# Split completion count for the expert-slot scatters, and filler matmuls on the tensor engine before the expert loop

A Trainium2 kernel in raw Bass, reviewed for correctness before it was run.

## The reference

~~~python
import numpy as np
import jax
import jax.numpy as jnp
def _softmax(x, axis=-1):
    return jax.nn.softmax(x, axis=axis)
def _gelu(x):
    return jax.nn.gelu(x, approximate=True)
def _silu(x):
    return jax.nn.silu(x)
def _sigmoid(x):
    return jax.nn.sigmoid(x)
def _layernorm(x, axis=-1, eps=1e-05):
    m = jnp.mean(x, axis=axis, keepdims=True)
    v = jnp.var(x, axis=axis, keepdims=True)
    return (x - m) / jnp.sqrt(v + eps)
def _scatter_add(tgt, idx, src, axis=0):
    return tgt.at[idx].add(src)
def _segment_sum(src, seg, n):
    return jax.ops.segment_sum(src, seg, n)
kernel_name = 'mk_conv_attn_hybrid_d2_conv_nhwc256_r4_64897f'
def setup_inputs(seed: int=0):
    np.random.seed(seed)
    _w = jnp.asarray
    def _rec_inputs():
        import jax
        import jax.numpy as jnp
        _gk = jax.random.key(seed)
        x = 7.22e-05 + 1 * jax.random.normal(jax.random.fold_in(_gk, 1), (8, 16, 16, 64), jnp.float32)
        return x
    x = _rec_inputs()
    def _L0_conv_setup():
        import jax, jax.numpy as jnp
        import numpy as np
        N, H, W, C = (8, 16, 16, 64)
        GC = 8
        G = C // GC
        K = 3
        KK = K * K
        DK = 3
        def _dcnv4(x, dw_w, dw_b, om_w, om_b, vp_w, vp_b, op_w):
            n, h, w, c = x.shape
            xdw = jax.lax.conv_general_dilated(x, dw_w, window_strides=(1, 1), padding='SAME', dimension_numbers=('NHWC', 'HWIO', 'NHWC'), feature_group_count=c) + dw_b
            om = (xdw @ om_w + om_b).reshape(n, h, w, G, KK * 3)
            offset = om[..., :2 * KK].reshape(n, h, w, G, KK, 2)
            mask = om[..., 2 * KK:]
            value = (x @ vp_w + vp_b).reshape(n, h, w, G, GC)
            kg = (jnp.arange(K) - (K - 1) // 2).astype(jnp.float32)
            ky = jnp.repeat(kg, K)
            kx = jnp.tile(kg, K)
            base_y = jnp.arange(h, dtype=jnp.float32).reshape(1, h, 1, 1, 1)
            base_x = jnp.arange(w, dtype=jnp.float32).reshape(1, 1, w, 1, 1)
            py = base_y + ky + offset[..., 1]
            px = base_x + kx + offset[..., 0]
            y0 = jnp.floor(py)
            x0 = jnp.floor(px)
            ty = py - y0
            tx = px - x0
            n_idx = jnp.arange(n).reshape(n, 1, 1, 1, 1)
            g_idx = jnp.arange(G).reshape(1, 1, 1, G, 1)
            def gather(yi, xi):
                valid = (yi >= 0) & (yi <= h - 1) & (xi >= 0) & (xi <= w - 1)
                yc = jnp.clip(yi, 0, h - 1).astype(jnp.int32)
                xc = jnp.clip(xi, 0, w - 1).astype(jnp.int32)
                v = value[n_idx, yc, xc, g_idx]
                return v * valid[..., None].astype(value.dtype)
            v00 = gather(y0, x0)
            v01 = gather(y0, x0 + 1)
            v10 = gather(y0 + 1, x0)
            v11 = gather(y0 + 1, x0 + 1)
            sampled = ((1 - ty) * (1 - tx))[..., None] * v00 + ((1 - ty) * tx)[..., None] * v01 + (ty * (1 - tx))[..., None] * v10 + (ty * tx)[..., None] * v11
            out = jnp.einsum('nhwgkc,nhwgk->nhwgc', sampled, mask).reshape(n, h, w, c)
            return out @ op_w
        key = jax.random.key(seed)
        ks = jax.random.split(key, 6)
        s = 0.02
        return {'x': jax.random.normal(ks[0], (N, H, W, C), jnp.float32), 'dw_w': jax.random.normal(ks[1], (DK, DK, 1, C), jnp.float32) * s, 'dw_b': jnp.zeros((C,), jnp.float32), 'om_w': jax.random.normal(ks[2], (C, G * KK * 3), jnp.float32) * s, 'om_b': jnp.zeros((G * KK * 3,), jnp.float32), 'vp_w': jax.random.normal(ks[3], (C, C), jnp.float32) * s, 'vp_b': jnp.zeros((C,), jnp.float32), 'op_w': jax.random.normal(ks[4], (C, C), jnp.float32) * s}
    _L0_conv_all = _L0_conv_setup()
    _L0_conv_in = {k: v for k, v in _L0_conv_all.items() if k in ('dw_w', 'dw_b', 'om_w', 'om_b', 'vp_w', 'vp_b', 'op_w')}
    del _L0_conv_all
    def _L1_attn_setup():
        import jax, jax.numpy as jnp
        import numpy as np
        B, N, F = (4, 1024, 64)
        key = jax.random.key(seed)
        ks = jax.random.split(key, 7)
        s = 1.0 / np.sqrt(F)
        return {'x': jax.random.normal(ks[0], (B, N, F), dtype=jnp.float32), 'Wq': jax.random.normal(ks[1], (F, F), dtype=jnp.float32) * s, 'bq': jnp.zeros((F,), dtype=jnp.float32), 'Wk': jax.random.normal(ks[2], (F, F), dtype=jnp.float32) * s, 'bk': jnp.zeros((F,), dtype=jnp.float32), 'Wv': jax.random.normal(ks[3], (F, F), dtype=jnp.float32) * s, 'bv': jnp.zeros((F,), dtype=jnp.float32)}
    _L1_attn_all = _L1_attn_setup()
    _L1_attn_in = {k: v for k, v in _L1_attn_all.items() if k in ('Wq', 'bq', 'Wk', 'bk', 'Wv', 'bv')}
    del _L1_attn_all
    def _L1_ffn_setup():
        import jax, jax.numpy as jnp
        import numpy as np
        D_MODEL = 64
        N_EXPERTS = 16
        HIDDEN = 128
        SCALE = 0.02
        key = jax.random.key(seed)
        ks = jax.random.split(key, 5)
        x = jax.random.normal(ks[0], (4, 2048, D_MODEL), dtype=jnp.float32)
        gate_w = jax.random.normal(ks[1], (D_MODEL, N_EXPERTS), dtype=jnp.float32) * SCALE
        gate_b = jnp.zeros((N_EXPERTS,), dtype=jnp.float32)
        w1 = jax.random.normal(ks[2], (N_EXPERTS, D_MODEL, HIDDEN), dtype=jnp.float32) * SCALE
        w2 = jax.random.normal(ks[3], (N_EXPERTS, D_MODEL, HIDDEN), dtype=jnp.float32) * SCALE
        w3 = jax.random.normal(ks[4], (N_EXPERTS, HIDDEN, D_MODEL), dtype=jnp.float32) * SCALE
        return {'x': x, 'gate_w': gate_w, 'gate_b': gate_b, 'w1': w1, 'w2': w2, 'w3': w3}
    _L1_ffn_all = _L1_ffn_setup()
    _L1_ffn_in = {k: v for k, v in _L1_ffn_all.items() if k in ('gate_w', 'gate_b', 'w1', 'w2', 'w3')}
    del _L1_ffn_all
    return {'x': x, 'L0_conv_dw_w': _L0_conv_in['dw_w'], 'L0_conv_dw_b': _L0_conv_in['dw_b'], 'L0_conv_om_w': _L0_conv_in['om_w'], 'L0_conv_om_b': _L0_conv_in['om_b'], 'L0_conv_vp_w': _L0_conv_in['vp_w'], 'L0_conv_vp_b': _L0_conv_in['vp_b'], 'L0_conv_op_w': _L0_conv_in['op_w'], 'L1_attn_Wq': _L1_attn_in['Wq'], 'L1_attn_bq': _L1_attn_in['bq'], 'L1_attn_Wk': _L1_attn_in['Wk'], 'L1_attn_bk': _L1_attn_in['bk'], 'L1_attn_Wv': _L1_attn_in['Wv'], 'L1_attn_bv': _L1_attn_in['bv'], 'L1_ffn_gate_w': _L1_ffn_in['gate_w'], 'L1_ffn_gate_b': _L1_ffn_in['gate_b'], 'L1_ffn_w1': _L1_ffn_in['w1'], 'L1_ffn_w2': _L1_ffn_in['w2'], 'L1_ffn_w3': _L1_ffn_in['w3']}
def reference(x, L0_conv_dw_w, L0_conv_dw_b, L0_conv_om_w, L0_conv_om_b, L0_conv_vp_w, L0_conv_vp_b, L0_conv_op_w, L1_attn_Wq, L1_attn_bq, L1_attn_Wk, L1_attn_bk, L1_attn_Wv, L1_attn_bv, L1_ffn_gate_w, L1_ffn_gate_b, L1_ffn_w1, L1_ffn_w2, L1_ffn_w3):
    import jax
    import jax.numpy as jnp
    def _L0_conv_ref(x, dw_w, dw_b, om_w, om_b, vp_w, vp_b, op_w):
        import jax, jax.numpy as jnp
        import numpy as np
        N, H, W, C = (8, 16, 16, 64)
        GC = 8
        G = C // GC
        K = 3
        KK = K * K
        DK = 3
        def _dcnv4(x, dw_w, dw_b, om_w, om_b, vp_w, vp_b, op_w):
            n, h, w, c = x.shape
            xdw = jax.lax.conv_general_dilated(x, dw_w, window_strides=(1, 1), padding='SAME', dimension_numbers=('NHWC', 'HWIO', 'NHWC'), feature_group_count=c) + dw_b
            om = (xdw @ om_w + om_b).reshape(n, h, w, G, KK * 3)
            offset = om[..., :2 * KK].reshape(n, h, w, G, KK, 2)
            mask = om[..., 2 * KK:]
            value = (x @ vp_w + vp_b).reshape(n, h, w, G, GC)
            kg = (jnp.arange(K) - (K - 1) // 2).astype(jnp.float32)
            ky = jnp.repeat(kg, K)
            kx = jnp.tile(kg, K)
            base_y = jnp.arange(h, dtype=jnp.float32).reshape(1, h, 1, 1, 1)
            base_x = jnp.arange(w, dtype=jnp.float32).reshape(1, 1, w, 1, 1)
            py = base_y + ky + offset[..., 1]
            px = base_x + kx + offset[..., 0]
            y0 = jnp.floor(py)
            x0 = jnp.floor(px)
            ty = py - y0
            tx = px - x0
            n_idx = jnp.arange(n).reshape(n, 1, 1, 1, 1)
            g_idx = jnp.arange(G).reshape(1, 1, 1, G, 1)
            def gather(yi, xi):
                valid = (yi >= 0) & (yi <= h - 1) & (xi >= 0) & (xi <= w - 1)
                yc = jnp.clip(yi, 0, h - 1).astype(jnp.int32)
                xc = jnp.clip(xi, 0, w - 1).astype(jnp.int32)
                v = value[n_idx, yc, xc, g_idx]
                return v * valid[..., None].astype(value.dtype)
            v00 = gather(y0, x0)
            v01 = gather(y0, x0 + 1)
            v10 = gather(y0 + 1, x0)
            v11 = gather(y0 + 1, x0 + 1)
            sampled = ((1 - ty) * (1 - tx))[..., None] * v00 + ((1 - ty) * tx)[..., None] * v01 + (ty * (1 - tx))[..., None] * v10 + (ty * tx)[..., None] * v11
            out = jnp.einsum('nhwgkc,nhwgk->nhwgc', sampled, mask).reshape(n, h, w, c)
            return out @ op_w
        return _dcnv4(x, dw_w, dw_b, om_w, om_b, vp_w, vp_b, op_w)
    def _L1_attn_ref(x, Wq, bq, Wk, bk, Wv, bv):
        import jax, jax.numpy as jnp
        import numpy as np
        B, N, F = (4, 1024, 64)
        q = jnp.einsum('bnf,gf->bng', x, Wq) + bq
        k = jnp.einsum('bnf,gf->bng', x, Wk) + bk
        v = jnp.einsum('bnf,gf->bng', x, Wv) + bv
        scale = jnp.sqrt(jnp.asarray(F, dtype=jnp.float32))
        scores = jnp.einsum('bnd,bmd->bnm', q, k) / scale
        weights = jax.nn.softmax(scores, axis=-1)
        return jnp.einsum('bnm,bmd->bnd', weights, v)
    def _L1_ffn_ref(x, gate_w, gate_b, w1, w2, w3):
        import jax, jax.numpy as jnp
        import numpy as np
        D_MODEL = 64
        N_EXPERTS = 16
        HIDDEN = 128
        SCALE = 0.02
        n_experts = w1.shape[0]
        logits = jnp.einsum('bsd,de->bse', x, gate_w) + gate_b
        probs = jax.nn.softmax(logits, axis=-1)
        top_probs, top_idx = jax.lax.top_k(probs, 2)
        top_probs = top_probs / jnp.sum(top_probs, axis=-1, keepdims=True)
        dispatch = jnp.sum(jax.nn.one_hot(top_idx, n_experts, dtype=x.dtype) * top_probs[..., None], axis=-2)
        h1 = jnp.einsum('bsd,edh->bseh', x, w1)
        h2 = jnp.einsum('bsd,edh->bseh', x, w2)
        hidden = jax.nn.silu(h1) * h2
        expert_out = jnp.einsum('bseh,eho->bseo', hidden, w3)
        return jnp.einsum('bseo,bse->bso', expert_out, dispatch)
    def _gn(v, G=32, eps=1e-05):
        B_, H_, W_, C_ = v.shape
        g = v.reshape(B_, H_, W_, G, C_ // G)
        m = jnp.mean(g, axis=(1, 2, 4), keepdims=True)
        s = jnp.var(g, axis=(1, 2, 4), keepdims=True)
        return ((g - m) / jnp.sqrt(s + eps)).reshape(v.shape)
    def _ln_c(v, eps=1e-06):
        m = jnp.mean(v, axis=-1, keepdims=True)
        s = jnp.var(v, axis=-1, keepdims=True)
        return (v - m) / jnp.sqrt(s + eps)
    def _ln_t(v, eps=1e-05):
        m = jnp.mean(v, axis=-1, keepdims=True)
        s = jnp.var(v, axis=-1, keepdims=True)
        return (v - m) / jnp.sqrt(s + eps)
    def _to_tokens(v):
        B_, H_, W_, C_ = v.shape
        return v.reshape(B_, H_ * W_, C_)
    def _from_tokens(t, like):
        return t.reshape(like.shape)
    x = x + _L0_conv_ref(_gn(x), L0_conv_dw_w, L0_conv_dw_b, L0_conv_om_w, L0_conv_om_b, L0_conv_vp_w, L0_conv_vp_b, L0_conv_op_w)
    t = _to_tokens(x)
    t = t + _L1_attn_ref(_ln_t(t), L1_attn_Wq, L1_attn_bq, L1_attn_Wk, L1_attn_bk, L1_attn_Wv, L1_attn_bv)
    t = t + _L1_ffn_ref(_ln_t(t), L1_ffn_gate_w, L1_ffn_gate_b, L1_ffn_w1, L1_ffn_w2, L1_ffn_w3)
    x = _from_tokens(t, x)
    return x
_drawn_inputs = setup_inputs
def setup_inputs(seed=0):
    import zlib
    import numpy as np
    out = dict(_drawn_inputs(seed))
    spreads = {'L0_conv_dw_b': (0.0, 0.8),
     'L0_conv_om_b': (0.0, 0.8),
     'L0_conv_vp_b': (0.0, 0.8),
     'L1_attn_bq': (0.0, 0.538),
     'L1_attn_bk': (0.0, 0.8),
     'L1_attn_bv': (0.0, 0.1),
     'L1_ffn_gate_b': (0.0, 0.8)}
    factors = {'L0_conv_dw_w': 8.0,
     'L0_conv_om_w': 8.0,
     'L0_conv_vp_w': 8.0,
     'L0_conv_op_w': 7.552,
     'L1_ffn_gate_w': 8.0,
     'L1_ffn_w1': 8.0,
     'L1_ffn_w2': 8.0,
     'L1_ffn_w3': 8.0}
    for name, (base, spread) in spreads.items():
        noise = np.random.default_rng([zlib.crc32(name.encode()), seed]).standard_normal(out[name].shape)
        drawn = base * np.exp(spread * noise) if base else spread * noise
        out[name] = jnp.asarray(drawn.astype(out[name].dtype))
    for name, factor in factors.items():
        out[name] = (out[name] * factor).astype(out[name].dtype)
    return out
~~~

## The kernel before

This version passed the check below.

Parts that the change does not touch are left out, as marked.

~~~python
from contextlib import ExitStack
import concourse.bass as bass
from concourse import mybir
F32 = mybir.dt.float32
F32R = mybir.dt.float32r
BF16 = mybir.dt.bfloat16
I32 = mybir.dt.int32
U32 = mybir.dt.uint32
ALU = mybir.AluOpType
ACT = mybir.ActivationFunctionType
AX_X = mybir.AxisListType.X
P = 128
IMAGES, H, W, C = 8, 16, 16, 64
PIX = H * W
TT = IMAGES * PIX // P
TPI = PIX // P
GROUPS = 8
GC = C // GROUPS
TAPS = 9
OFFSETS = 2 * TAPS
OMJ = 3 * TAPS
DUO = 2
DUOS = GROUPS // DUO
QUADS = 4
SLABS = IMAGES // 2
SELS = 9
ROWS = 120
BANK = 512
PAIRS = (TAPS + 1) // 2
BATCHES = TAPS
WPI = 2 * BATCHES
TRING, PROD, LAG = 3, 4, 1
EXPERTS, HIDDEN = 16, 128
SCALE = float(C) ** -0.5
GN_EPS, LN_EPS = 1e-5, 1e-5
COUPLES = IMAGES // 2
CAP = IMAGES * PIX
DEAD = EXPERTS * CAP
ROW = C + 2
STEPS = (2 * CAP - EXPERTS) // P + EXPERTS
BLANK = 16 * ROW
BLANKS = 9
# ... lines 43 to 49 left out
KEEP = {"pair": P, "fold": 2 * 32, "rows": DUO, "vp_w": 2 * C, "vp_bias": 2 * DUO * GC, "op_w": C, "dw": TAPS,
        "dw_bias": 1, "om_b": QUADS, "kernel_at": QUADS}
START = {"om_w": QUADS * P, "sel": SELS * P, "grid": QUADS * PIX}
KEEP_COLS, START_COLS = sum(KEEP.values()), sum(START.values())
# ... lines 54 to 59 left out
def conv_stage(nc, d, t_tok, pack, pack_in, slots, blank_in):
    with ExitStack() as ctx:
        def sb(name, shape, dt=F32, where=ctx):
            return where.enter_context(nc.sbuf_tensor(name, shape, dt))
        def sem(name):
            return ctx.enter_context(nc.semaphore(name))
# ... lines 66 to 110 left out
        ps_t = [ctx.enter_context(nc.psum_tensor(f"ps_t{i}", [P, 2, BANK], F32)) for i in range(TRING)]
        ps_d = ctx.enter_context(nc.psum_tensor("ps_d", [P, BANK], F32))
        ps_m = ctx.enter_context(nc.psum_tensor("ps_m", [P, BANK], F32))
# ... lines 114 to 152 left out
        Y, X, M = 0, 1, 2
        REPS = [(Y, 0), (M, 0), (Y, 1), (M, 1), (X, 0), (Y, 2), (M, 2), (Y, 3), (M, 3), (Y, 4), (M, 4),
                (X, 1), (X, 2), (X, 3)]
        JOBS = [("om", 0), ("om", 1), ("v", 0)] + [("rep", r) for r in range(len(REPS))]
        JOBS.insert(2 * LAG + 1, ("out", 0))
        RESIDUAL_AT = 2 * LAG + 1
        TAPS_AT = (4, 5, 7, 8, 10, 11, 13, 14, 16)
        XV_AT = 6
        FIRST = [(Y, 0), (M, 0), (X, 0), (Y, 1), (M, 1), (X, 1), (Y, 2),
                 (M, 2), (X, 2), (Y, 3), (M, 3), (X, 3), (M, 4), (Y, 4)]
        BY_ACT = [job for job in FIRST if job[0] == Y or job == (X, 3)]
        BY_DVE = [job for job in FIRST if job not in BY_ACT]
        TURNED = 2
        FIRST_B = PAIRS - TURNED
# ... lines 167 to 175 left out
        @block.sync
        def _(sp):
            sp.dma_start(x_turned[:, :, :, :].rearrange("p s y x -> p (s y x)"), d["x_turned"]).then_inc(x_in, 16)
            sp.dma_start(keep[:, :], d["keep"]).then_inc(keep_in, 16)
            sp.dma_start(start[:, :], d["start"]).then_inc(start_in, 16)
            sp.dma_start(t_tok[:, :, :], xview).then_inc(tokens_in, 16)
            sp.dma_start(pack[:, :], d["attention"]).then_inc(pack_in, 16)
            def blank_slots(first, last):
                view = slots[0:DEAD, :].rearrange("(p r) c -> p (r c)", p=P).rearrange("p (j a b) -> p j a b", a=2, b=BLANK)
                for j in range(first, last):
                    sp.dma_start(view[:, j, :, :], spread(blank[:, :], 1, 2)).then_inc(blank_in, 16)
            def fill(n, par):
                used = count(sp, WPI * (n - 1))
                if positive(used):
                    sp.wait_ge(weighted, used)
                for k in range(PAIRS):
                    sp.wait_ge(a_done, PAIRS * n + k + 1)
                    for m in range(DUOS):
                        src = a[32 * m:32 * m + 32, pair_taps(k), :]
                        sp.dma_start(a_rep[par][:, m, pair_taps(k), :],
                                     src.unsqueeze(1).broadcast_to([32, 4, src.shape[1], PIX]))\
                          .then_inc(a_filled[k][m // 2], 16)
            sp.wait_ge(blanked, 1)
            blank_slots(0, 3)
            fill(0, 0)
            blank_slots(3, 5)
            fill(1, 1)
            blank_slots(5, 8)
            sp.dma_start(slots[DEAD:DEAD + P, :], blank[:, 0:ROW]).then_inc(blank_in, 16)
            with sp.Fori(1, IMAGES // 2) as it:
                for par in range(2):
                    fill(2 * it + par, par)
# ... lines 208 to 623 left out
            image(IMAGES - 2, 0, None, None, True)
            image(IMAGES - 1, 1, None, None, False)
            residual(IMAGES - 1)
        @block.gpsimd
        def _(pool):
            pool.memset(minus_half[:, :], -0.5).then_inc(zeroed, 1)
            pool.memset(xpad[:, :, :, :], 0.0).then_inc(zeroed, 1)
            pool.memset(blank[:, :], 1.0).then_inc(blanked, 1)
            pool.wait_ge(zeroed, 2)
            pool.wait_ge(gn_steps, 5)
            pool.tensor_tensor(grstd[:, :], gvar_eps[:, :], minus_half[:, :], ALU.pow).then_inc(gn_pow, 1)
            def low_offsets(half, n):
                if half == 0 and positive(n):
                    pool.wait_ge(a_done, PAIRS * n)
                pool.wait_ge(om_high, 2 * n + half + 1)
                q = slice(2 * half, 2 * half + 2)
                pool.tensor_tensor(om_r[64:ROWS, q, :], om_f[64:ROWS, q, :], om_r[64:ROWS, q, :].bitcast(F32),
                                   ALU.subtract).then_inc(om_low, 1)
            def tables(n, par, slab):
                pool.wait_ge(keep_in, 16)
                pool.wait_ge(om_low, 2 * n + 2)
                pool.wait_ge(v_done, slab + 1)
                if positive(WPI * (n - 1)):
                    pool.wait_ge(sampled, WPI * (n - 1))
                for j in range(DUO):
                    op = pool.tensor_tensor(vt[par][:, :, j, :, :].rearrange("p h y c -> p y h c"),
                                            v_sb[:, :, par, j, :].rearrange("p y (h c) -> p y h c", h=2),
                                            spread(spread(spread(rows[:, j], 1, H), 2, 2), 3, 4), ALU.mult)
                op.then_inc(vt_ready, 1)
            def masked(k, n, par):
                pool.wait_ge(a_hat, PAIRS * n + k + 1)
                if isinstance(n, int) and n == 0:
                    pool.wait_ge(first_out, BY_DVE.index((M, k)) + 1)
                v = a[:, pair_taps(k), :]
                wide = 2 if k < PAIRS - 1 else 1
                pool.tensor_tensor(v, v, mask[(PAIRS * par + k) % 2][:, 0:wide, :], ALU.mult).then_inc(a_done, 1)
            def image(n, par, slab):
                low_offsets(0, n)
                low_offsets(1, n)
                tables(n, par, slab)
                for k in range(PAIRS):
                    masked(k, n, par)
            image(0, 0, 0)
            image(1, 1, 0)
            image(2, 0, 1)
            with pool.Fori(1, IMAGES // 2 - 1) as it:
                image(2 * it + 1, 1, it)
                image(2 * it + 2, 0, it + 1)
            image(IMAGES - 1, 1, SLABS - 1)
ATTENTION = {"q_w": P, "k_w": P, "v_w": P, "v_bias": P, "gate_w": 2 * EXPERTS, "gate_bias": EXPERTS, "ident": P,
             "ones": P, "before": P, "q_bias": 1, "k_bias": 1, "expert_row": EXPERTS, "expert_at": EXPERTS,
             "step_at": 1, "step_row": 1}
ATTENTION_COLS = sum(ATTENTION.values())
def token_stage(nc, d, out, t_tok, pack, pack_in, rows, parts, blank_in):
    K = 2 * TPI
    RING, WRING = 12, 6
    LOADS = 4
    CHUNKS = 2 * COUPLES
    HALF = K // 2
    LN_STEPS = 2 * K + 1
    GATE_STEPS = 2 * K + 3
    with ExitStack() as ctx:
        def sb(name, shape, dt=F32):
            return ctx.enter_context(nc.sbuf_tensor(name, shape, dt))
        def ps(name):
            return ctx.enter_context(nc.psum_tensor(name, [P, 2, BANK], F32))
        def sem(name):
            return ctx.enter_context(nc.semaphore(name))
        two = range(2)
        at = {n: pack[:, cols] for n, cols in zip(ATTENTION, columns(ATTENTION))}
        ident, ones, q_bias, k_bias = at["ident"], at["ones"], at["q_bias"], at["k_bias"]
        minus_half = sb("minus_half2", [P, K])
        stats = [sb(f"ln_stats{s}", [P, K, 6]) for s in two]
        moments = [sb(f"ln_moments{s}", [P, COUPLES, K, 2]) for s in two]
        var_eps = [sb(f"ln_var{s}", [P, COUPLES, K]) for s in two]
        rstd = [sb(f"ln_rstd{s}", [P, COUPLES, K]) for s in two]
        normed = [sb(f"ln_out{s}", [P, TPI, 2, C]) for s in two]
        xt = [sb(f"xt{s}", [P, TPI * P]) for s in two]
        q_s = sb("q_s", [P, PIX])
        k_s = sb("k_s", [P, PIX])
        v_sb = [sb(f"v_tok{b}", [P, TPI, 2, C + 1]) for b in two]
        top = sb("score_max", [P, K])
        ntop = sb("score_nmax", [P, K])
        prob = sb("prob", [P, 2, TPI, PIX])
        prob_t = sb("prob_t", [P, 2, TPI, PIX])
        rsum = sb("prob_rsum", [P, K])
        logit = sb("logit", [P, K, EXPERTS])
        top8 = sb("top8", [P, K, 8])
        idx8 = sb("idx8", [P, K, 8], U32)
        gap = sb("gap", [P, K])
        gap_exp = sb("gap_exp", [P, K])
        gap_sum = sb("gap_sum", [P, K])
        chosen = sb("chosen", [P, K, 2])
        hot = sb("hot", [P, K, 2, EXPERTS])
        hots = sb("hots", [P, K, EXPERTS])
        tally = sb("tally", [P, COUPLES, EXPERTS])
        pick = sb("pick", [P, K, 2, EXPERTS])
        slot_f = sb("slot_f", [P, K, 2])
        slot_at = sb("slot_at", [P, TT, 2], I32)
        stage = sb("stage", [P, TT, 2, ROW])
        full = sb("full", [P, EXPERTS], I32)
        tiles = sb("tiles", [P, EXPERTS], I32)
        flat = sb("flat", [P, EXPERTS])
        ends = sb("ends", [P, EXPERTS])
        skip = sb("skip", [P, EXPERTS])
        past = sb("past", [P, EXPERTS])
        skipped = sb("skipped", [P, EXPERTS])
        sums = sb("sums", [P, 2])
        cols = sb("cols", [P, 2])
        table = sb("table", [2, P], I32)
        x_in = [sb(f"x_in{b}", [P, C + ROW]) for b in range(RING)]
        w_in = [sb(f"w_in{b}", [P, HIDDEN + C]) for b in range(WRING)]
        xs = [sb(f"xs{b}", [P, P]) for b in two]
        gated = [sb(f"gated{b}", [P, P]) for b in two]
        hidden = [sb(f"hidden{b}", [P, P]) for b in two]
        y_sb = [sb(f"y_sb{b}", [P, C]) for b in range(RING)]
        both = [sb(f"both{b}", [P, HALF, 2, C]) for b in range(CHUNKS)]
        added = [sb(f"added{b}", [P, HALF, C]) for b in range(CHUNKS)]
        bank_xv, bank_s, bank_p, bank_go = ps("ps_xv"), ps("ps_s"), ps("ps_p"), ps("ps_go")
        ps_x = [bank_xv[:, 0, 0:PIX], bank_go[:, 0, 0:PIX]]
        ps_qk = bank_xv[:, 0, :].rearrange("p (w x) -> p w x", w=2)
        ps_v = bank_xv[:, 1, 0:2 * P]
        ps_c = bank_xv[:, 1, 0:EXPERTS]
        ps_tab = bank_xv[0:2, 1, P:2 * P]
        ps_s = bank_s[:, :, :].rearrange("p i (t x) -> p i t x", t=TPI)
        ps_p = bank_p[:, :, :].rearrange("p i (k x) -> p i k x", k=TPI)
        ps_g = bank_go[:, 0, 0:K * EXPERTS]
        ps_r = bank_go[:, 0, K * EXPERTS:2 * K * EXPERTS]
        ps_o = bank_go[:, 1, 0:K * (C + 1)].rearrange("p (k c) -> p k c", k=K)
        ps_xt = [bank_xv[:, b, 0:P] for b in two]
        ps_h1 = [bank_s[:, b, 0:P] for b in two]
        ps_h2 = [bank_p[:, b, 0:P] for b in two]
        ps_y = [bank_go[:, b, 0:C] for b in two]
        cleared = sem("cleared2")
        ln_stat = [sem(f"ln_stat{s}") for s in two]
        ln_pow = [sem(f"ln_pow{s}") for s in two]
        ln_done = [sem(f"ln_done{s}") for s in two]
        x_ps = [sem(f"x_ps{s}") for s in two]
        x_done = [sem(f"x_done{s}") for s in two]
        qk_ps = sem("qk_ps")
        v_ps = sem("v_ps2")
        q_done = sem("q_done")
        k_done = sem("k_done")
        v_done = sem("v_done2")
        s_ps = sem("s_ps")
        max_step = sem("max_step")
        exp_done = sem("exp_done")
        p_ps = sem("p_ps")
        p_done = sem("p_done")
        o_ps = sem("o_ps")
        rsum_done = sem("rsum_done")
        res_done = sem("res_done")
        g_ps = sem("g_ps")
        g_step = sem("g_step")
        gap_done = sem("gap_done")
        gap_expd = sem("gap_expd")
        hots_done = sem("hots_done")
        tallied = sem("tallied")
        r_ps = sem("r_ps")
        pick_step = sem("pick_step")
        slot_step = sem("slot_step")
        slot_done = sem("slot_done")
        share_step = sem("share_step")
        share_done = sem("share_done")
        staged = sem("staged")
        placed = sem("placed")
        c_ps = sem("c_ps")
        tab_step = sem("tab_step")
        cols_done = sem("cols_done")
        tab_ps = sem("tab_ps")
        tab_done = sem("tab_done")
        x_here = [sem(f"x_here{b}") for b in range(RING)]
        w_here = [sem(f"w_here{b}") for b in range(WRING)]
        sent = [sem(f"sent{b}") for b in range(RING)]
        xt_ps = sem("xt_ps")
        xs_done = sem("xs_done")
        h_ps = sem("h_ps")
        silu_done = sem("silu_done")
        hidden_done = sem("hidden_done")
        y_ps = sem("y_ps")
        y_done = sem("y_done")
        both_in = [sem(f"both_in{b}") for b in range(CHUNKS)]
        sum_done = sem("sum_done")
        finished = sem("finished")
        stored = sem("stored")
        out_view = out.rearrange("n h w c -> (n h w) c").rearrange("(t p) c -> p t c", p=P)
        parts_view = parts.rearrange("(t p w) c -> p t w c", p=P, w=2)
        w_rows = d["experts"]
        def table_values(eng, line, s, most):
            ahead = min(LOADS, STEPS - s)
            return nc.values_load_multi_w_load_instructions(
                table[line:line + 1, s:s + ahead], engines=(eng.engine,), min_val=0, max_val=most,
                skip_runtime_bounds_check_because="the table's entries are clamped where they are made")[1]
        def uses(s):
            return s // RING + 1
        block = ctx.enter_context(nc.Block())
        @block.sync
        def _(sp):
            sp.wait_ge(tab_done, 1)
            sp.wait_ge(placed, 16 * 2 * TT)
            for s in range(STEPS):
                b = s % RING
                if s % LOADS == 0:
                    at_rows = table_values(sp, 0, s, DEAD)
                row = at_rows[s % LOADS]
                if positive(s - RING + 1):
                    sp.wait_ge(sent[b], 16 * (uses(s) - 1))
                sp.dma_start(x_in[b][:, 0:C], rows[bass.ds(row, P), 0:C]).then_inc(x_here[b], 16)
                sp.dma_start(x_in[b][:, C:C + ROW], rows[bass.ds(row, P), :]).then_inc(x_here[b], 16)
            for b in range(RING):
                sp.wait_ge(sent[b], 16 * ((STEPS - 1 - b) // RING + 1))
            for c in range(0, CHUNKS, 2):
                sp.dma_start(both[c][:, :, :, :], parts_view[:, HALF * c:HALF * (c + 1), :, :]).then_inc(both_in[c], 16)
            for c in range(0, CHUNKS, 2):
                sp.wait_ge(finished, c + 1)
                sp.dma_start(out_view[:, HALF * c:HALF * (c + 1), :], t_tok[:, HALF * c:HALF * (c + 1), :])\
                  .then_inc(stored, 16)
            sp.wait_ge(stored, 16 * CHUNKS)
        @block.vector
        def _(dve):
            def ln_stats(s, q):
                if s:
                    dve.wait_ge(res_done, q + 1)
                for k in range(K):
                    dve.bn_stats(stats[s][:, k, :], t_tok[:, K * q + k, :]).then_inc(ln_stat[s], 1)
            def ln_moments(s, q):
                dve.wait_ge(ln_stat[s], LN_STEPS * q + K)
                for k in range(K):
                    dve.bn_aggr(moments[s][:, q, k, :], stats[s][:, k, :]).then_inc(ln_stat[s], 1)
            def ln_variance(s, q):
                dve.wait_ge(ln_stat[s], LN_STEPS * q + 2 * K)
                dve.tensor_scalar(var_eps[s][:, q, :], moments[s][:, q, :, 1], LN_EPS, None, ALU.add)\
                   .then_inc(ln_stat[s], 1)
            def ln_apply(s, q):
                dve.wait_ge(ln_pow[s], q + 1)
                if positive(q):
                    dve.wait_ge(x_ps[s], q)
                    if s:
                        dve.wait_ge(staged, 2 * q)
                for k in range(K):
                    i, t = divmod(k, TPI)
                    op = dve.tensor_scalar(normed[s][:, t, i, :], t_tok[:, K * q + k, :], moments[s][:, q, k, 0:1],
                                           rstd[s][:, q, k:k + 1], ALU.subtract, ALU.mult)
                op.then_inc(ln_done[s], 1)
            def score_max(q):
                dve.wait_ge(s_ps, q + 1)
                dve.tensor_reduce(top[:, :], bank_s[:, :, :].rearrange("p i (t x) -> p (i t) x", t=TPI), AX_X, ALU.max)\
                   .then_inc(max_step, 1)
            def score_negate(q):
                dve.wait_ge(max_step, 2 * q + 1)
                if positive(q):
                    dve.wait_ge(exp_done, K * q)
                dve.tensor_scalar(ntop[:, :], top[:, :], -SCALE, None, ALU.mult).then_inc(max_step, 1)
            def invert_sums(q):
                dve.wait_ge(o_ps, q + 1)
                dve.reciprocal(rsum[:, :], ps_o[:, :, C]).then_inc(rsum_done, 1)
            def add_values(q):
# ... lines 881 to 1000 left out
            residual(0)
            ln(1, 0)
            largest(1)
            ln_apply(1, 0)
            ln_apply(0, 3)
            choose(0)
            residual(1)
            ln(1, 1)
            largest(2)
            ln_apply(1, 1)
            place(0)
            choose(1)
            residual(2)
            ln(1, 2)
            largest(3)
            ln_apply(1, 2)
            place(1)
            choose(2)
            residual(3)
            ln(1, 3)
            place(2)
            ln_apply(1, 3)
            choose(3)
            place(3)
            step_table()
            keep_x(0)
            keep_x(1)
            hide(0)
            for s in range(STEPS):
                if s + 2 < STEPS:
                    keep_x(s + 2)
                if s + 1 < STEPS:
                    hide(s + 1)
            for c in range(CHUNKS):
                finish(c)
        @block.gpsimd
        def _(pool):
            pool.memset(minus_half[:, :], -0.5).then_inc(cleared, 1)
            for b in two:
                pool.memset(v_sb[b][:, :, :, C:C + 1], 1.0).then_inc(cleared, 1)
            pool.iota(stage[:, :, :, C + 1:C + 2].bitcast(I32), [[2 * P, TT], [1, 2]], base=0, channel_multiplier=2)\
                .then_inc(cleared, 1)
            pool.wait_ge(cleared, 4)
            def power(s, q):
                pool.wait_ge(ln_stat[s], LN_STEPS * (q + 1))
                pool.tensor_tensor(rstd[s][:, q, :], var_eps[s][:, q, :], minus_half[:, :], ALU.pow)\
                    .then_inc(ln_pow[s], 1)
            def place(q, half):
                pool.wait_ge(staged, 2 * (q + 1))
                pool.wait_ge(blank_in, 16 * BLANKS)
                pool.wait_ge(slot_done, q + 1)
                pool.wait_ge(share_done, q + 1)
                for k in range(K * q + HALF * half, K * q + HALF * (half + 1)):
                    for w in two:
                        pool.indirect_dma_start(
                            out=rows[:, :], out_offset=bass.IndirectOffsetOnAxis(ap=slot_at[:, k, w:w + 1], axis=0),
                            in_=stage[:, k, w, :], in_offset=None)\
                            .then_inc(placed, 16)
            def send(s):
                b = s % RING
                pool.wait_ge(y_done, s + 1)
                pool.indirect_dma_start(
                    out=parts[:, :],
                    out_offset=bass.IndirectOffsetOnAxis(ap=x_in[b][:, C + ROW - 1:C + ROW].bitcast(I32), axis=0),
                    in_=y_sb[b][:, :], in_offset=None, bounds_check=last_part, oob_is_err=False)\
                    .then_inc(sent[b], 16)
            for q in range(COUPLES):
                power(0, q)
            power(1, 0)
            power(1, 1)
            place(0, 0)
            power(1, 2)
            place(0, 1)
            place(1, 0)
            power(1, 3)
            place(1, 1)
            for q in (2, 3):
                for half in two:
                    place(q, half)
            last_part = pool.snap(2 * TT * P - 1)
            for s in range(STEPS):
                send(s)
        @block.scalar
        def _(act):
            act.wait_ge(pack_in, 16)
            def turned(s, q):
                act.wait_ge(x_ps[s], q + 1)
                if positive(q):
                    act.wait_ge(g_ps if s else v_ps, q)
                act.activation(xt[s][:, :], ps_x[s], ACT.Copy).then_inc(x_done[s], 1)
            def copy_qk(q):
                act.wait_ge(qk_ps, q + 1)
                if positive(q):
                    act.wait_ge(s_ps, q)
                act.activation(q_s[:, :], ps_qk[:, 0, :], ACT.Identity, bias=q_bias).then_inc(q_done, 1)
                act.activation(k_s[:, :], ps_qk[:, 1, :], ACT.Identity, bias=k_bias).then_inc(k_done, 1)
            def copy_v(q):
                act.wait_ge(v_ps, q + 1)
                act.wait_ge(cleared, 4)
                if positive(q - 1):
                    act.wait_ge(o_ps, q - 1)
                act.activation(v_sb[q % 2][:, :, :, 0:C], ps_v.rearrange("p (t i c) -> p t i c", t=TPI, i=2), ACT.Copy)\
                   .then_inc(v_done, 1)
            def exps(q, i):
                act.wait_ge(max_step, 2 * q + 2)
                if positive(q):
                    act.wait_ge(p_ps, 2 * q)
                for t in range(TPI):
                    k = TPI * i + t
                    act.activation(prob[:, i, t, :], ps_s[:, i, t, :], ACT.Exp, bias=ntop[:, k:k + 1], scale=SCALE)\
                       .then_inc(exp_done, 1)
            def copy_p(q, i):
                act.wait_ge(p_ps, 2 * q + i + 1)
                if positive(q):
                    act.wait_ge(o_ps, q)
# ... lines 1116 to 1205 left out
        def _(pe):
            pe.wait_ge(pack_in, 16)
            def turn(s, q):
# ... lines 1209 to 1211 left out
                for t in range(TPI):
                    mm = pe.transpose(ps_x[s][:, t * P:(t + 1) * P],
                                      normed[s][:, t, :, :].rearrange("p i c -> p (i c)"), ident)
                mm.then_inc(x_ps[s], 1)
            def project_qk(q):
# ... lines 1217 to 1225 left out
                    mm = pe.matmul(ps_v[:, t * P:(t + 1) * P], ones, at["v_bias"], start=False, stop=True)
                mm.then_inc(v_ps, 1)
            def scores(q):
                pe.wait_ge(q_done, q + 1)
                pe.wait_ge(k_done, q + 1)
                if positive(q):
                    pe.wait_ge(exp_done, K * q)
                for t in range(TPI):
                    for i in two:
                        h = slice(64 * i, 64 * i + 64)
                        mm = pe.matmul(ps_s[:, i, t, :], q_s[h, t * P:(t + 1) * P], k_s[h, :], start=True, stop=True)
                mm.then_inc(s_ps, 1)
            def turn_p(q):
                for i in two:
                    pe.wait_ge(exp_done, K * q + TPI * (i + 1))
                    if positive(2 * (q - 1) + i + 1):
                        pe.wait_ge(p_done, 2 * (q - 1) + i + 1)
                    for t in range(TPI):
                        for k in range(TPI):
                            mm = pe.transpose(ps_p[:, i, k, t * P:(t + 1) * P], prob[:, i, t, k * P:(k + 1) * P], ident)
                    mm.then_inc(p_ps, 1)
            def values(q):
                pe.wait_ge(v_done, q + 1)
                if positive(q):
                    pe.wait_ge(res_done, q)
                for i in two:
                    pe.wait_ge(p_done, 2 * q + i + 1)
                    for t in range(TPI):
                        for k in range(TPI):
                            mm = pe.matmul(ps_o[:, TPI * i + t, :], prob_t[:, i, k, t * P:(t + 1) * P],
                                           v_sb[q % 2][:, k, i, :], start=k == 0, stop=k == TPI - 1)
                mm.then_inc(o_ps, 1)
            def gate_product(q):
                pe.wait_ge(x_done[1], q + 1)
                for t in range(TPI):
                    mm = pe.matmul(ps_g[:, 2 * EXPERTS * t:2 * EXPERTS * (t + 1)], xt[1][:, t * P:(t + 1) * P],
                                   at["gate_w"], start=True, stop=True)
                mm.then_inc(g_ps, 1)
            def rank(q):
                pe.wait_ge(hots_done, q + 1)
                pe.matmul(ps_r, at["before"], hots[:, :, :].rearrange("p k e -> p (k e)"), start=True, stop=False)
                for k in range(K - 1):
                    pe.matmul(ps_r[:, EXPERTS * (k + 1):], ones, spread(hots[:, k, :], 1, K - 1 - k),
                              start=False, stop=False)
                if positive(q):
                    pe.wait_ge(tallied, q)
                for c in range(q):
                    pe.matmul(ps_r, ones, spread(tally[:, c, :], 1, K), start=False, stop=False)
                pe.matmul(ps_r, ones, spread(at["expert_row"], 1, K), start=False, stop=True).then_inc(r_ps, 1)
            def counts():
                pe.wait_ge(tallied, COUPLES)
                pe.wait_ge(v_done, COUPLES)
                for c in range(COUPLES):
                    mm = pe.matmul(ps_c, ones, tally[:, c, :], start=c == 0, stop=c == COUPLES - 1)
                mm.then_inc(c_ps, 1)
                pe.wait_ge(cols_done, 2)
                pe.matmul(ps_tab, cols[:, :], ident, start=True, stop=True).then_inc(tab_ps, 1)
            def turn_in(s):
                b = s % RING
                pe.wait_ge(x_here[b], 32 * uses(s))
                if positive(s - 1):
                    pe.wait_ge(xs_done, s - 1)
                pe.transpose(ps_xt[s % 2], x_in[b][:, 0:2 * C], ident).then_inc(xt_ps, 1)
            def products(s):
                b = s % WRING
                pe.wait_ge(xs_done, s + 1)
                pe.wait_ge(w_here[b], 16 * (s // WRING + 1))
                if positive(s - 1):
                    pe.wait_ge(hidden_done, s - 1)
                pe.matmul(ps_h1[s % 2], w_in[b][0:C, 0:HIDDEN], xs[s % 2][0:C, :], start=True, stop=True)
                pe.matmul(ps_h2[s % 2], w_in[b][C:P, 0:HIDDEN], xs[s % 2][C:P, :], start=True, stop=True)\
                  .then_inc(h_ps, 1)
            def output(s):
                b = s % WRING
                pe.wait_ge(hidden_done, s + 1)
                if positive(s - 1):
                    pe.wait_ge(y_done, s - 1)
                pe.matmul(ps_y[s % 2], hidden[s % 2][:, :], w_in[b][:, HIDDEN:HIDDEN + C], start=True, stop=True)\
                  .then_inc(y_ps, 1)
            turn(0, 0)
            project_qk(0)
            project_v(0)
            scores(0)
            turn(0, 1)
            project_qk(1)
            turn_p(0)
            values(0)
            scores(1)
            project_v(1)
            turn(0, 2)
            project_qk(2)
            turn(1, 0)
            project_v(2)
            turn_p(1)
            gate_product(0)
            values(1)
            scores(2)
            rank(0)
            turn(0, 3)
            project_qk(3)
            project_v(3)
            turn(1, 1)
            turn_p(2)
            gate_product(1)
            values(2)
            scores(3)
            rank(1)
            turn(1, 2)
            turn_p(3)
            gate_product(2)
            values(3)
            rank(2)
            turn(1, 3)
            gate_product(3)
            rank(3)
            counts()
            turn_in(0)
            turn_in(1)
            products(0)
            for s in range(STEPS):
                if s + 2 < STEPS:
                    turn_in(s + 2)
                if s + 1 < STEPS:
                    products(s + 1)
                output(s)
def shape_arrays(np):
    ident = np.eye(P, dtype=np.float32)
    pair = np.zeros((P, P), np.float32)
    for r in range(P):
        pair[r, r] = pair[r, r ^ 1] = 0.5
    fold = np.zeros((P, 2, 32), np.float32)
    for r in range(P):
        for h in range(2):
            fold[r, h, GC * h + 4 * (r // 64) + r % 4] = 1.0
    rows = (np.arange(P)[:, None] // 16 % DUO == np.arange(DUO)).astype(np.float32)
    sel = np.zeros((P, SELS, P), np.float32)
    at = np.arange(P)
    for which in range(SELS):
        for part in (0, 64):
            sel[part + 8 * min(which, 6) + at // 16, which, at] = 1.0
        if which in (0, 1, 6):
            sel[ROWS, which], sel[ROWS + 1, which] = -(at % 16), 1.0
        if which in (2, 3, 7):
            sel[ROWS, which], sel[ROWS + 2, which] = -(at % 16), 1.0
    grid = np.zeros((P, QUADS, H, W), np.float32)
    grid[ROWS] = 1.0
    grid[ROWS + 1] = np.arange(H)[:, None]
    grid[ROWS + 2] = np.arange(W)[None, :]
    kernel_at = np.zeros((P, QUADS), np.float32)
    for q in range(QUADS):
        for r, (tap, kind) in enumerate(places(q)):
            step = (tap % 3 - 1, tap // 3 - 1, 0)[kind]
            for part in (0, 64):
                kernel_at[part + 8 * r:part + 8 * r + 8, q] = step
    first = np.zeros((P, 1), np.float32)
    first[0] = 1.0
    expert_at = np.arange(EXPERTS, dtype=np.float32)[None, :]
    step_at = at.astype(np.float32).reshape(P, 1)
    return {"ident": ident, "pair": pair, "ones": np.ones((P, P), np.float32),
            "before": (at[:, None] < at[None, :]).astype(np.float32), "expert_row": first * expert_at * CAP,
            "expert_at": np.repeat(expert_at, P, 0), "step_at": step_at, "step_row": step_at * P,
            "fold": fold.reshape(P, -1), "rows": rows, "sel": sel.reshape(P, -1),
            "grid": grid.reshape(P, -1), "kernel_at": kernel_at}
def places(q):
    y, x, m = 1, 0, 2
    rows = [(2 * q, y), (2 * q + 1, y), (2 * q, x), (2 * q + 1, x), (2 * q, m), (2 * q + 1, m)]
    return rows + ([(TAPS - 1, (y, x, m)[q])] if q < 3 else [])
def laid_out(inputs, np):
    f = {k: np.asarray(v) for k, v in inputs.items()}
    rows = lambda v: np.ascontiguousarray(np.repeat(v.reshape(1, -1), P, 0))
    twice = lambda a: np.ascontiguousarray(np.concatenate([a, a], 0))
    om = f["L0_conv_om_w"].reshape(C, GROUPS, OMJ)
    bias = f["L0_conv_om_b"].reshape(GROUPS, OMJ)
    om_w = np.zeros((C, QUADS, P), om.dtype)
# ... lines 1400 to 1409 left out
    vp_bias = np.repeat(np.tile(f["L0_conv_vp_b"].reshape(DUOS, DUO * GC), (1, 2)), 32, 0)
# ... lines 1411 to 1436 left out
def program(nc, d, out):
    rows = nc.dram_tensor("rows", (DEAD + P, ROW), F32).ap()
    parts = nc.dram_tensor("parts", (2 * TT * P, C), F32).ap()
    with ExitStack() as ctx:
        t_tok = ctx.enter_context(nc.sbuf_tensor("t_tok", [P, TT, C], F32))
        pack = ctx.enter_context(nc.sbuf_tensor("attention_pack", [P, ATTENTION_COLS], F32))
        pack_in = ctx.enter_context(nc.semaphore("pack_in"))
        blank_in = ctx.enter_context(nc.semaphore("blank_in"))
        conv_stage(nc, d, t_tok, pack, pack_in, rows, blank_in)
        token_stage(nc, d, out, t_tok, pack, pack_in, rows, parts, blank_in)
def kernel(**inputs):
# ... lines 1448 to 1452 left out
    d = {name: nc.dram_tensor(f"in_{name}", a.shape, mybir.dt.from_np(a.dtype), kind="ExternalInput").ap()
         for name, a in arrays.items()}
    out = nc.dram_tensor("out", (IMAGES, H, W, C), F32, kind="ExternalOutput").ap()
# ... lines 1456 to 1459 left out
~~~

## The change

Between `counts()` and the first `turn_in`, the tensor engine sits idle while the 32 indirect scatters into `rows` drain, so its clock falls back before the expert loop starts. The change counts the first 26 scatters on `placed` and the last 6 on a new semaphore, `placed_last`. The tensor engine can then wait for a late point in the scatter phase and run six 512-column matmuls into a score bank that is no longer needed. The sync queue waits for both counts, so expert rows are still loaded only once every scatter has landed.

~~~diff
--- before.py
+++ after.py
@@ -677,8 +677,9 @@
 def token_stage(nc, d, out, t_tok, pack, pack_in, rows, parts, blank_in):
     K = 2 * TPI
     RING, WRING = 12, 6
     LOADS = 4
+    BUSY, BUSY_FROM = 6, 26
     CHUNKS = 2 * COUPLES
     HALF = K // 2
     LN_STEPS = 2 * K + 1
     GATE_STEPS = 2 * K + 3
@@ -786,8 +787,9 @@
         share_step = sem("share_step")
         share_done = sem("share_done")
         staged = sem("staged")
         placed = sem("placed")
+        placed_last = sem("placed_last")
         c_ps = sem("c_ps")
         tab_step = sem("tab_step")
         cols_done = sem("cols_done")
         tab_ps = sem("tab_ps")
@@ -819,9 +821,10 @@
         block = ctx.enter_context(nc.Block())
         @block.sync
         def _(sp):
             sp.wait_ge(tab_done, 1)
-            sp.wait_ge(placed, 16 * 2 * TT)
+            sp.wait_ge(placed, 16 * BUSY_FROM)
+            sp.wait_ge(placed_last, 16 * (2 * TT - BUSY_FROM))
             for s in range(STEPS):
                 b = s % RING
                 if s % LOADS == 0:
                     at_rows = table_values(sp, 0, s, DEAD)
@@ -1054,9 +1057,9 @@
                     for w in two:
                         pool.indirect_dma_start(
                             out=rows[:, :], out_offset=bass.IndirectOffsetOnAxis(ap=slot_at[:, k, w:w + 1], axis=0),
                             in_=stage[:, k, w, :], in_offset=None)\
-                            .then_inc(placed, 16)
+                            .then_inc(placed if 2 * k + w < BUSY_FROM else placed_last, 16)
             def send(s):
                 b = s % RING
                 pool.wait_ge(y_done, s + 1)
                 pool.indirect_dma_start(
@@ -1279,8 +1282,14 @@
                     mm = pe.matmul(ps_c, ones, tally[:, c, :], start=c == 0, stop=c == COUPLES - 1)
                 mm.then_inc(c_ps, 1)
                 pe.wait_ge(cols_done, 2)
                 pe.matmul(ps_tab, cols[:, :], ident, start=True, stop=True).then_inc(tab_ps, 1)
+            def keep_busy():
+                pe.wait_ge(exp_done, K * COUPLES)
+                pe.wait_ge(placed, 16 * BUSY_FROM)
+                for _ in range(BUSY):
+                    pe.matmul(bank_s[:, 0, :], ident, prob[:, 0, :, :].rearrange("p t x -> p (t x)"),
+                              start=True, stop=True)
             def turn_in(s):
                 b = s % RING
                 pe.wait_ge(x_here[b], 32 * uses(s))
                 if positive(s - 1):
@@ -1338,8 +1347,9 @@
             turn(1, 3)
             gate_product(3)
             rank(3)
             counts()
+            keep_busy()
             turn_in(0)
             turn_in(1)
             products(0)
             for s in range(STEPS):
~~~

## The check

The check is the build for the chip, then a run in the instruction-level simulator with its race detector on. The run must end, and the outputs must be finite and agree with the reference within bounds. The ways it can end:

A. it passes
B. a data race: two accesses to the same memory (SBUF, PSUM or DRAM) that nothing orders, a PSUM bank conflict among them
C. a semaphore race: a wait that different increments can meet, or an increment or clear that is not ordered with a wait and can change what the wait sees
D. deadlock or hang: instructions wait on each other for ever, whether the build finds the cycle, the simulator stops, or the run times out
E. NaN or inf turns up in an output or on the way
F. wrong values: finite, but they differ from the reference by more than the check allows
G. a read of memory that was never written or still holds another tile's data, or an access out of bounds
H. the build refuses the kernel: no space, an operand or instruction that the hardware rules do not allow, or a check of the builder such as low-precision accumulation
I. the chip stops the program with an error

## The review, before the run

**Scatter counts.** `TT` is 16, so there are 32 scatters. `place(q, half)` covers `k` from 0 to 15 once each: `K` is 4, `HALF` is 2, and all eight (q, half) pairs are called. The selector `2 * k + w < BUSY_FROM` therefore runs over 0..31. It sends 26 scatters to `placed` (416) and 6 to `placed_last` (96).

The sync queue waits for `16 * BUSY_FROM` = 416 and `16 * (2 * TT - BUSY_FROM)` = 96. Each is the full total of its semaphore. No subset of in-flight DMAs can meet either wait, so partial completions cannot pass it. The loads of `rows` remain ordered after all 32 scatters.

The tensor engine's wait on `placed` is the same full 416, so it is unambiguous too. Had it waited for 416 on the old shared semaphore, increments from later scatters could have met it. The split removes that.

**Deadlock.** `keep_busy()` stalls PE until 26 scatters land. Those need `staged`, `blank_in`, `slot_done` and `share_done`. The PE work they depend on ends with `rank(3)`, which is issued earlier. `counts()` has already issued its table matmul. The Pool queue issues all `place` calls before any `send`, and only `send` needs later PE work. No cycle appears.

`exp_done` reaches 4 per couple, so 16 in all. That equals `K * COUPLES`, and `turn_p(3)` already waits for it.

**PSUM bank `bank_s[:, 0, :]`.**
- The last write before the filler is `scores(3)`.
- Its ACT readers are `exps(3, i)`, and PE waits for all 16 `exp_done`.
- Its DVE reader is `score_max(3)`. It increments `max_step`; `score_negate(3)` waits for that and increments again; `exps` waits for `2 * q + 2`. The `exp_done` wait covers this reader transitively.
- The next user is `products(0)`, which writes `ps_h1[0]` in the same bank from PE. It follows in program order and also waits for `xs_done`, which depends on the transpose issued after the filler.
- ACT touches `ps_h1` only after `h_ps`.

No engine shares the bank with the filler. The transposes and the table work use `bank_xv`.

**Six overlapping writes.** All come from PE with `start=True, stop=True`. The Trainium skill's PSUM page says matmuls complete in program order. Existing code such as `rank` already writes the same columns repeatedly without waits. The result is never read, and `products` begins with `start=True`, so no stale written-bit reaches a result.

**Operand `prob[:, 0, :, :]`.** It is `[128, 2, 256]`, flattened to 512 contiguous fp32 columns. `exps` wrote both `t` slices on all partitions, ordered by `exp_done`. No visible code writes `prob` later. Values are exponentials of max-shifted scores, so they are finite.

**Legality.** The output is 512 fp32, exactly one bank. The moving width is 512, the limit the TensorE page gives for every dtype. `ident` is fp32 `[128, 128]` and `pack_in` was awaited at the top. The `rearrange` has the same form as that of `normed` in `turn`.

**Semaphore budget.** The token stage reaches about 92 semaphores plus `pack_in` and `blank_in`, below the 256 on the core, of which some are reserved. The new one is incremented only by the Pool queue, in 16s.

**Least trust.** A wait for `placed` at 512 in the omitted DVE or ACT lines would now hang, since `placed` stops at 416. The visible consumers of `rows` are all on the sync queue, and `stage` and `slot_at` hold every token tile separately. Neither needs a reuse guard on `placed`, so such a wait is unlikely. A lesser doubt is how the race detector treats consecutive same-engine overwrites of unread PSUM. The accumulation chains suggest it trusts PE order.

Numerics of the outputs are untouched.

Chances: A 93%, B 2%, C 1%, D 2%, E 0.3%, F 0.5%, G 0.4%, H 0.6%, I 0.2%.

Forecast: A.

## The result

The version passed the check. It also gave the right result on a Trainium2 chip.

## An earlier try

An earlier version of this change failed with a semaphore race:

~~~text
SemaphoreRace: PE (I-5633) waits for semaphore $185 placed >= 416, which can be met by Pool (I-4276) (incremented it to 16), Pool (I-4279) (incremented it to 32), Pool (I-4282) (incremented it to 48), Pool (I-4285) (incremented it to 64), Pool (I-4294) (incremented it to 80), Pool (I-4297) (incremented it to 96), Pool (I-4300) (incremented it to 112), Pool (I-4303) (incremented it to 128), Pool (I-4310) (incremented it to 144), Pool (I-4313) (incremented it to 160), Pool (I-4316) (incremented it to 176), Pool (I-4319) (incremented it to 192), Pool (I-4328) (incremented it to 208), Pool (I-4331) (incremented it to 224), Pool (I-4334) (incremented it to 240), Pool (I-4337) (incremented it to 256), Pool (I-4344) (incremented it to 272), Pool (I-4347) (incremented it to 288), Pool (I-4350) (incremented it to 304), Pool (I-4353) (incremented it to 320), Pool (I-4360) (incremented it to 336), Pool (I-4363) (incremented it to 352), Pool (I-4366) (incremented it to 368), Pool (I-4369) (incremented it to 384), Pool (I-4376) (incremented it to 400), Pool (I-4379) (incremented it to 416) and also by Pool (I-4300) (incremented it to 112), Pool (I-4303) (incremented it to 128), Pool (I-4310) (incremented it to 144), Pool (I-4313) (incremented it to 160), Pool (I-4316) (incremented it to 176), [cut]
~~~

From that version to this one:

~~~diff
--- before.py
+++ after.py
@@ -782,18 +782,19 @@
         tallied = sem("tallied")
         r_ps = sem("r_ps")
         pick_step = sem("pick_step")
         slot_step = sem("slot_step")
         slot_done = sem("slot_done")
         share_step = sem("share_step")
         share_done = sem("share_done")
         staged = sem("staged")
         placed = sem("placed")
+        placed_last = sem("placed_last")
         c_ps = sem("c_ps")
         tab_step = sem("tab_step")
         cols_done = sem("cols_done")
         tab_ps = sem("tab_ps")
         tab_done = sem("tab_done")
         x_here = [sem(f"x_here{b}") for b in range(RING)]
         w_here = [sem(f"w_here{b}") for b in range(WRING)]
         sent = [sem(f"sent{b}") for b in range(RING)]
         xt_ps = sem("xt_ps")
@@ -815,19 +816,20 @@
             return nc.values_load_multi_w_load_instructions(
                 table[line:line + 1, s:s + ahead], engines=(eng.engine,), min_val=0, max_val=most,
                 skip_runtime_bounds_check_because="the table's entries are clamped where they are made")[1]
         def uses(s):
             return s // RING + 1
         block = ctx.enter_context(nc.Block())
         @block.sync
         def _(sp):
             sp.wait_ge(tab_done, 1)
-            sp.wait_ge(placed, 16 * 2 * TT)
+            sp.wait_ge(placed, 16 * BUSY_FROM)
+            sp.wait_ge(placed_last, 16 * (2 * TT - BUSY_FROM))
             for s in range(STEPS):
                 b = s % RING
                 if s % LOADS == 0:
                     at_rows = table_values(sp, 0, s, DEAD)
                 row = at_rows[s % LOADS]
                 if positive(s - RING + 1):
                     sp.wait_ge(sent[b], 16 * (uses(s) - 1))
                 sp.dma_start(x_in[b][:, 0:C], rows[bass.ds(row, P), 0:C]).then_inc(x_here[b], 16)
                 sp.dma_start(x_in[b][:, C:C + ROW], rows[bass.ds(row, P), :]).then_inc(x_here[b], 16)
@@ -1050,19 +1052,19 @@
                 pool.wait_ge(staged, 2 * (q + 1))
                 pool.wait_ge(blank_in, 16 * BLANKS)
                 pool.wait_ge(slot_done, q + 1)
                 pool.wait_ge(share_done, q + 1)
                 for k in range(K * q + HALF * half, K * q + HALF * (half + 1)):
                     for w in two:
                         pool.indirect_dma_start(
                             out=rows[:, :], out_offset=bass.IndirectOffsetOnAxis(ap=slot_at[:, k, w:w + 1], axis=0),
                             in_=stage[:, k, w, :], in_offset=None)\
-                            .then_inc(placed, 16)
+                            .then_inc(placed if 2 * k + w < BUSY_FROM else placed_last, 16)
             def send(s):
                 b = s % RING
                 pool.wait_ge(y_done, s + 1)
                 pool.indirect_dma_start(
                     out=parts[:, :],
                     out_offset=bass.IndirectOffsetOnAxis(ap=x_in[b][:, C + ROW - 1:C + ROW].bitcast(I32), axis=0),
                     in_=y_sb[b][:, :], in_offset=None, bounds_check=last_part, oob_is_err=False)\
                     .then_inc(sent[b], 16)
             for q in range(COUPLES):
~~~

## Which parts matter

Each of these was run through the same check:

- the change without its part at lines 823 to 823 (from `sp.wait_ge(placed, 16 * 2 * TT)`) of the kernel before: deadlocked ("DeadlockException: Deadlock detected! / simulate(): machine quiescent with 15 timeline(s) still parked — deadlock: /   core 0 I-3147: parked on SemWait { wait: SyncWait { sync_type: semaphore, id: 185, ant_name: Some("placed"), wait_mode: sem_ge_imm, wait_value: Some(512), wait_reg: None }, receive_overhead_ns: 0 }")
- the change without its part at lines 1058 to 1058 (from `.then_inc(placed, 16)`) of the kernel before: failed with a semaphore race ("SemaphoreRace: SP (I-3143) waits for semaphore $185 placed >= 416, which can be met by Pool (I-4277) (incremented it to 16), Pool (I-4280) (incremented it to 32), Pool (I-4283) (incremented it to 48), Pool (I-4286) (incremented it to 64), Pool (I-4295) (incremented it to 80), Pool (I-4298) (incremented it to 96), Pool (I-4301) (incremented it to 112), Pool (I-4304) (incremented it to 128), Pool (I-4311) (incremented it to 144), Pool (I-4314) (incremented it to 160), Pool (I-4317) (incremented it to 176), Pool (I-4320) (incremented it to 192), Pool (I-432")

## Why

**The scatter count is decided by the runs shown.** There are 2 * TT = 32 indirect scatters into `rows`, each adding 16. The earlier try put all 32 on `placed`, and PE waited for 416, the worth of 26. The checker reported that the wait "can be met by" one set of 26 increments "and also by" another. The first list starts at I-4276. The second starts at I-4300, the seventh scatter of the first list, so as far as it is printed it leaves out the first six. A count of 26 out of 32 does not say which 26.

The Trainium skill's page "DMA: Bandwidth & Descriptors" gives the reason. A DMA's engines finish independently, and transfers in flight on one semaphore can fill each other's counts.

**The split makes each wait a full total.** In `placed if 2 * k + w < BUSY_FROM else placed_last`, `k` is the global tile index. It starts at `K * q + HALF * half` and runs over 0..15.
- `2 * k + w` reaches 25 at k = 12, w = 1, so 26 scatters add 416 to `placed`.
- The tiles k = 13, 14 and 15 give six scatters, 96 on `placed_last`.

Every wait on either semaphore shown now asks for everything that semaphore will ever receive. Only one set of increments can meet it.

**The run without the routing line confirms this.** All 32 increments went back to `placed`, and the checker raised the same kind of race. This time it named SP's own wait for 416.

**The SP side must change too.** With the old `sp.wait_ge(placed, 16 * 2 * TT)` kept, the run deadlocked on `placed` with wait_value 512.
- In code order that wait stands after `tab_done` and before any load of `x_in`.
- Pool issues its 32 scatters before its first `send`. 26 of them raise `placed` to 416 and six raise `placed_last`.
- No later instruction increments `placed`, so the waiter stays 96 short. By the code, PE then waits in `turn_in(0)` for `x_here`, and Pool waits in `send(0)` for `y_done`.

In the passing version SP waits for 416 and for 96. All 32 scatters have then landed before `rows` is read.

**The PE wait closes no cycle.** `keep_busy()` comes after `rank(3)` and `counts()`, the last PE work the scatters and the table need. Pool issues all `place` calls before any `send`. The next PE step, `turn_in(0)`, needs SP's loads, which wait for all 32 scatters anyway.

**The filler's bank is free.** The matmuls write `bank_s[:, 0, :]`.
- Its earlier readers are `score_max(3)` and `exps(3, ...)`. `pe.wait_ge(exp_done, K * COUPLES)` asks for 16, the full total.
- `exps` itself waits for `max_step` at `2 * q + 2`, which `score_negate` raises only after `score_max`. Both readers are therefore covered.
- `turn_p(3)` already waits for `exp_done` 12 + 4 = 16, so the new wait repeats an order that exists. Dropping it is not run.
- The next writer is `products(0)`, on the same engine, with `start=True`. No one reads the filler's result.

**The filler's operands are written and legal.** `prob[:, 0, :, :]` is 512 fp32 columns filled by `exps`. The output is one full bank.

**Small slips, not run.** `<=` in the selector would give 27 and 5 scatters. Then 416 of 432 on `placed` is ambiguous again, and `placed_last` stops at 80 below the awaited 96. Using a couple-local `k` would send everything to `placed`.

**Not settled.** No timing is shown, so whether six matmuls from the 26th scatter on help is open. Filler with other sizes or in another bank is not run.

## On a chip

This version also gave the right result on a Trainium2 chip, but a right result does not by itself show a wait to be unambiguous; that rests on the counts in the code and the checker's messages. Whether the filler keeps the array's clock up is open: the skill's TensorE page says idle gaps of about 3.4 µs throttle it, and no timing is shown.

## The review in hindsight

The forecast was right. The deciding step was counting the selector over 0..31 and concluding "Each is the full total of its semaphore." The review also said that a wait for 416 on the shared semaphore could have been met by "increments from later scatters", which is what the earlier try reported.

Its place of least trust was also sound: it said a leftover wait for `placed` at 512 would hang, and the run that kept the old SP wait did hang at 512. The pass shows that no such wait remains in the lines left out.

One supporting line is loose. "The transposes and the table work use `bank_xv`" holds for the work next to the filler, `ps_xt` and `ps_tab`. Earlier transposes also use `bank_go` and `bank_p`. Neither is `bank_s`, so the conclusion stands.

## What to carry to other kernels

When a new waiter wants to know that some of a batch of DMAs in flight together have landed, do not wait for a partial count on the semaphore they all share; give that part its own semaphore and wait for its full total. After such a split, recompute every existing wait on the old semaphore, because its total has shrunk and a wait for the old total never ends; a waiter that needs the whole batch must also wait for the new semaphore's total. Check that the increments routed to each semaphore add up to the awaited numbers, using the real range of the loop variables in the selector.
